# A change to a kernel

A Trainium2 kernel in raw Bass. Each change is traced through the code before it is run; then its result is given, and at the end why.

## The inputs

From the reference program:

~~~python
kernel_name = 'mk_adj_resnorm_d2_adj_r2_d921f2'
~~~

The reference program's inputs, by name, type and shape:

~~~text
x: float32 [16, 512, 128]
adj: float32 [512, 512]
L0_gnn_Wg0: float32 [128, 128]
L0_gnn_bg0: float32 [128]
L0_gnn_Wg1: float32 [128, 128]
L0_gnn_bg1: float32 [128]
L0_gnn_Wih: float32 [4, 512, 128]
L0_gnn_Whh: float32 [4, 512, 128]
L0_gnn_bih: float32 [4, 512]
L0_gnn_bhh: float32 [4, 512]
L1_gnn_W_lin: float32 [128, 128]
L1_gnn_W_val: float32 [128, 128]
L1_gnn_a: float32 [4, 32]
L1_gnn_W_out: float32 [128, 128]
L1_gnn_src: int32 [256]
L1_gnn_dst: int32 [256]
~~~

## The kernel

This version passes the check below. Parts that the changes do not touch are left out, as marked.

~~~python
import concourse.bass as bass
from concourse import mybir
from contextlib import ExitStack
B, T, D = 16, 512, 128
G = 4
ITERS = B // G
NC = T // 128
HEADS, E = 4, 256
EC = E // 128
SKIPS = 4
R, Q = 12, 43
RFULL = T - R * (Q - 1)
CUT = RFULL * Q
W = 2 * G * Q
W4 = 3 * (G // 2) * Q
EPS = 1e-5
LOG_EPS = 1e-8
SLOPE = 0.2
FAR = 3e38
GI, GF, GG, GO = range(4)
C_ID, C_MASK, C_NODE, C_NROW, C_IOTA, C_EDGE, C_ONES, C_EALL, C_END = (
    0, 128, 192, 196, 708, 964, 966, 1094, 1606)
def lstm_jobs():
    jobs = [(1, 0, s, s % 3) for s in range(6)]
    for p, chunks in ((2, 3), (3, 2), (4, 2)):
        jobs += [(p, t, k, k) for t in range(p) for k in range(chunks)]
    return jobs
LSTM = lstm_jobs()
NL = len(LSTM)
def width(job):
    return W4 if job[0] == 4 else W
def gates_of(job):
    return [GI, GG, GO] if job[1] == 0 else [GI, GG, GF, GO]
def done_before(n):
    p, t, k, _ = LSTM[n]
    if p == 1:
        return 0
    last = {2: (1, 0, 2 * k + 1), 3: (2, 1, k + 1), 4: (3, 2, 1)}[p]
    return 1 + next(m for m, j in enumerate(LSTM) if j[:3] == last)
def last_user(n):
    return next((m for m in range(n - 1, -1, -1) if LSTM[m][3] == LSTM[n][3]), None)
GATES = sum(len(gates_of(j)) for j in LSTM)
def gates_before(n):
    return sum(len(gates_of(j)) for j in LSTM[:n])
FIRST_TEXT = "X0 X1 U0 U1 W Z0 Z1 Y0 Y1 LW H0 H1"
BODY_TEXT = """
    0 X0+ 1 S0- 2 X1+ U0+ 3 A0- S1- 4 U1+ 5 A1-
    6 GX0- 7 Z0+ 8 GX1- 9 Z1+ 10 Q- 11 V-
    12 Y0+ 13 SC- 14 Y1+ 15 AB0- 16 AB1- 17 MW-
    18 O0- 19 O1- 20 T0- 21 F0- T1- 22 F1- 23 24 25
    H0+ K H1+ N0 N1
"""
LAST_TEXT = "S0- S1- A0- A1- GX0- GX1- Q- V- SC- AB0- AB1- MW- O0- O1- T0- T1- F0- F1-"
ONCE = {1: "P", 3: "E", 6: "L", 8: "LN"}
def parse(text):
    jobs = []
    for word in text.split():
        name = word.rstrip("+-")
        jobs.append((int(name) if name.isdigit() else name, word.count("+") - word.count("-")))
    return jobs
BODY = parse(BODY_TEXT)
def body(i):
    out = []
    for job, off in BODY:
        if 0 <= i + off < ITERS:
            out.append((job, i + off))
        if i == 0 and off == 0 and job in ONCE:
            out.append((ONCE[job], 0))
    return out
BEFORE = parse(FIRST_TEXT)
AFTER = [(job, ITERS + off) for job, off in parse(LAST_TEXT)]
EVERY = BEFORE + [j for i in range(ITERS) for j in body(i)] + AFTER
assert len(set(EVERY)) == len(EVERY) == ITERS * (len(BODY)) + len(ONCE) + 2
TAKES = {"W": 2, "P": 1, "E": 2, "L": 2, "LN": 1, "Q": 2, "V": 2, "SC": 1, "AB0": 1, "AB1": 1, "MW": 2}
TAKES.update({f"{name}{k}": 2 for name in "U Z Y H N GX O".split() for k in range(2)})
TAKES.update({n: len(gates_of(LSTM[n])) for n in range(NL)})
def ring():
    banks, held, at, holder = {}, {}, 0, [None] * 8
    for job in EVERY:
        if job[0] not in TAKES:
            continue
        banks[job] = [(at + n) % 8 for n in range(TAKES[job[0]])]
        at = (at + TAKES[job[0]]) % 8
        held[job] = list(dict.fromkeys(holder[n] for n in banks[job] if holder[n]))
        for n in banks[job]:
            holder[n] = job
    return banks, held
BANKS, HELD_BY = ring()
# ... lines 89 to 93 left out
READ_OUT = {"SC": ("shifted", 1, 1), "Q": ("lrelu_ready", 2, 2), "V": ("v_copied", 2, 2), "MW": ("mw_ready", 2, 2)}
# ... lines 95 to 102 left out
AHEAD = 1
DVE_LINKS = 53
def build(nc, x, adjT, consts, edge_col, edge_row, w_gnn, b_gnn0, b_gnn1, w_ih, w_hh, b_ih, b_hh,
          a_col, out):
    f32, f32r, i32 = mybir.dt.float32, mybir.dt.float32r, mybir.dt.int32
    ALU, ACT, AX = mybir.AluOpType, mybir.ActivationFunctionType, mybir.AxisListType
    HI, LO = 0, 1
    ctx = ExitStack()
    with ctx:
        def sb(name, shape, dt=f32):
            return ctx.enter_context(nc.sbuf_tensor(name, shape, dt))
        def sem(name):
            return ctx.enter_context(nc.semaphore(name))
# ... lines 116 to 129 left out
        half_c = sb("half_c", [128, 1])
# ... lines 131 to 133 left out
        buf_b = sb("buf_b", [128, 2, G, T], f32r)
        h_t = sb("h_t", [128, 2, R, G, Q], f32r)
        gates = sb("gates", [128, 3, 4, W])
        cell = sb("cell", [128, 3, W])
        rec = sb("rec", [128, 3, 2, W], f32r)
        hn = sb("hn", [128, G, T])
        res = sb("res", [128, G, NC, D])
        buf_c = sb("buf_c", [128, 2, G, T], f32r)
        buf_d = sb("buf_d", [128, 2, G, T], f32r)
        stats = sb("stats", [128, G * NC, 6])
        mv = sb("mv", [128, G * NC, 2])
        rstd = sb("rstd", [128, G * NC])
        sm = sb("sm", [16, 3, E])
        ps = ctx.enter_context(nc.psum_tensor("ps", [128, 8, 512], f32))
        names = ("ld_x0 ld_x1 ld_res0 ld_res1 ld_adj0 ld_adj1 ld_adj2 ld_adj3 ld_const ld_edge ld_ident ld_w ld_lw ld_b st_out0 st_out1 "
                 "cleared adj_hi adj_split w_hi w_split lw_hi lw_split0 lw_split1 row_sums bias_terms keyed "
                 "keys_spread ranked sorted selections dst_rows edge_adj edge_rows log_done "
                 "x_hi x_ready u_full u_hi u_ready z_full z_sum z_hi h1_ready z2_full z2_sum z2_hi z2_ready "
                 "h2_full h2_hi h2_ready gate_full gate_act cell_ready tanh_done h_hi h_ready "
                 "hn_ready n_full var_ready rstd_ready x1_norm x1_hi x1_ready gx_full gx_hi gx_ready "
                 "q_full q_scaled v_full v_copied lrelu_ready sc_full shifted exp_done attn_ready ab_full "
                 "m_ready m_hi m_split mw_full mw_hi mw_ready out_full out_ready "
                 "n_summed out_summed ones_r dve_chain").split()
        S = {n: sem(n) for n in names}
        block = ctx.enter_context(nc.Block())
        def need(eng, name, value):
            if not isinstance(value, int) or value > 0:
                eng.wait_ge(S[name], value)
        def in_order(eng, handle):
            for job, g in BEFORE + body(0):
                handle(job, g, g)
            with eng.Fori(1, ITERS - 1) as i:
                for job, off in BODY:
                    handle(job, i + off, 1 + off)
            for job, g in body(ITERS - 1) + AFTER:
                handle(job, g, g)
        def bank(job, like, n):
            return ps[:, BANKS[job, like][n], :]
        def gate_bank(job, like, g):
            return bank(job, like, gates_of(LSTM[job]).index(g))
        def flat(ap):
            return ap.rearrange("p c d -> p (c d)")
        PAIR = {f"{name}{k}": (2 * k, 2 * k + 1) for name in "X U Z Y H N S A GX T F O".split() for k in range(2)}
        def toks(hl, job, step=None):
            p, t, k, _ = job
            t = t if step is None else step
            if p == 1:
                return h_t[:, hl, 2 * k:2 * k + 2, :, :].rearrange("p r b q -> p r (b q)")
            if p == 2:
                return h_t[:, hl, 4 * k + t:4 * k + t + 3:2, :, :].rearrange("p r b q -> p r (b q)")
            if p == 3:
                return h_t[:, hl, 6 * k + t:6 * k + t + 4:3, :, :].rearrange("p r b q -> p r (b q)")
            h = G // 2
            return h_t[:, hl, t:t + 9:4, h * k:h * k + h, :].rearrange("p r b q -> p r (b q)")
        def cols(ap, job):
            n = 3 if job[0] == 4 else 2
            return ap[:, 0:width(job)].rearrange("p (r c) -> p r c", r=n)
        def pieces(b):
            for r0, r1, c0, c1, q in ((0, RFULL, 0, CUT, Q), (RFULL, R, CUT, T, Q - 1)):
                yield r0, r1, slice(c0, c1), q
# ... lines 194 to 204 left out
        def C(a, b):
            return const_t[:, a - C_NODE:b - C_NODE]
        ones1 = cell[0:1, 0, 0:128]
        edge_f = sb("edge_f", [128, 4])
        small = sb("small", [128, 24])
        ones_r = rec[:, 0, HI, 0:128]
        @block.sync
        def _(sp):
            for c in range(NC):
                sp.dma_start(raw_adj[:, c, :], adjT[:, c]).then_inc(S[f"ld_adj{c}"], 16)
            def load_x(it):
                for b in range(G):
                    if G * it + b >= 2:
                        sp.wait_ge(S["x_ready"], G * it + b - 1)
                    sp.dma_start(x_in[:, b % 2, :, :], x[it, :, b]).then_inc(S[f"ld_x{b % 2}"], 16)
            load_x(0)
            sp.dma_start(lw_raw[:, 0, :, :], w_ih).then_inc(S["ld_lw"], 16)
            sp.dma_start(lw_raw[:, 1, :, :], w_hh).then_inc(S["ld_lw"], 16)
            sp.wait_ge(S["adj_split"], NC)
            sp.dma_start(const_t, consts[:, C_NODE:C_EALL]).then_inc(S["ld_const"], 16)
            for it in range(ITERS):
                if it + 1 < ITERS:
                    load_x(it + 1)
                for k in range(2):
                    pair = slice(2 * k, 2 * k + 2)
                    if it == 0:
                        sp.wait_ge(S["log_done"], 1)
                    else:
                        sp.wait_ge(S["out_ready"], 2 * (it - 1) + k + 1)
                        sp.dma_start(out[it - 1, :, pair], res[:, pair, :, :]).then_inc(S[f"st_out{k}"], 16)
                        sp.wait_ge(S[f"st_out{k}"], 16 * it)
                    sp.dma_start(res[:, pair, :, :], x[it, :, pair]).then_inc(S[f"ld_res{k}"], 16)
            for k in range(2):
                pair = slice(2 * k, 2 * k + 2)
                sp.wait_ge(S["out_ready"], 2 * (ITERS - 1) + k + 1)
                sp.dma_start(out[ITERS - 1, :, pair], res[:, pair, :, :]).then_inc(S[f"st_out{k}"], 16)
            for k in range(2):
                sp.wait_ge(S[f"st_out{k}"], 16 * ITERS)
        @block.gpsimd
        def _(pool):
            pool.memset(ones_r.bitcast(f32), 1.0).then_inc(S["ones_r"], 1)
            pool.memset(ones1, 1.0).then_inc(S["ones_r"], 1)
            pool.memset(h_t[:, :, :, :, :].bitcast(f32), 0.0).then_inc(S["cleared"], 1)
            pool.memset(half_c[:, :], -0.5).then_inc(S["cleared"], 1)
            pool.memset(eps8[:, :], LOG_EPS).then_inc(S["cleared"], 1)
            pool.memset(seg[:, :, :], 0.0).then_inc(S["cleared"], 1)
            def handle(job, i, like):
                if job in ("X0", "X1"):
                    for b in PAIR[job]:
                        pool.wait_ge(S["x_hi"], 4 * i + b + 1)
                        pool.tensor_tensor(buf_a[:, LO, b, :], flat(x_in[:, b % 2]), buf_a[:, HI, b, :].bitcast(f32),
                                           ALU.subtract).then_inc(S["x_ready"], 1)
                elif job == "K":
                    pool.wait_ge(S["h_ready"], NL * i + NL)
                    need(pool, "m_split", 2 * i)
                    for b in range(G):
                        for r0, r1, c, q in pieces(b):
                            hi, lo = (h_t[:, hl, r0:r1, b, 0:q].bitcast(f32) for hl in (HI, LO))
                            pool.tensor_tensor(hn[:, b, c].rearrange("p (r q) -> p r q", q=q), hi, lo, ALU.add)\
                                .then_inc(S["hn_ready"], 1)
                elif job == "LW":
                    pool.wait_ge(S["lw_hi"], 2)
                    pool.tensor_tensor(wl_s[:, LO, 1, :, :], lw_raw[:, 1, :, :], wl_s[:, HI, 1, :, :].bitcast(f32),
                                       ALU.subtract).then_inc(S["lw_split1"], 1)
                elif job in ("S0", "S1", "T0", "T1"):
                    k = int(job[1])
                    pool.wait_ge(S["var_ready"], 4 * i + 2 * (job[0] == "T") + k + 1)
                    r = rstd[:, 8 * k:8 * k + 8]
                    pool.tensor_tensor(r, r, half_c[:, 0:1].broadcast_to([128, 8]), ALU.pow)\
                        .then_inc(S["rstd_ready"], 1)
                elif job in ("A0", "A1"):
                    for b in PAIR[job]:
                        pool.wait_ge(S["x1_hi"], 4 * i + b + 1)
                        pool.tensor_tensor(buf_c[:, LO, b, :], flat(res[:, b]), buf_c[:, HI, b, :].bitcast(f32),
                                           ALU.subtract).then_inc(S["x1_ready"], 1)
                elif job in ("AB0", "AB1"):
                    k = int(job[2])
                    pool.wait_ge(S["m_hi"], 2 * i + k + 1)
                    pool.tensor_tensor(buf_c[:, LO, k, :], hn[:, 2 + k, :], buf_c[:, HI, k, :].bitcast(f32),
                                       ALU.subtract).then_inc(S["m_split"], 1)
            in_order(pool, handle)
        @block.scalar
        def _(act):
            act.dma_start(w_raw, w_gnn).then_inc(S["ld_w"], 16)
            act.dma_start(b1_t[0:1, :], b_gnn1).then_inc(S["ld_b"], 16)
            act.dma_start(small[:, 0:1], b_gnn0).then_inc(S["ld_b"], 16)
            act.dma_start(small[:, 1:2], a_col).then_inc(S["ld_b"], 16)
            act.dma_start(lbias[:, 0, :, :], b_ih).then_inc(S["ld_b"], 16)
            act.dma_start(lbias[:, 1, :, :], b_hh).then_inc(S["ld_b"], 16)
            act.dma_start(ident[:, :], consts[:, C_ID:C_ID + 128]).then_inc(S["ld_ident"], 16)
            act.dma_start(a_blk[:, :, :].rearrange("p b h -> p (b h)"),
                          consts[:, C_MASK:C_MASK + 64]).then_inc(S["ld_b"], 16)
            act.dma_start(eall[:, :, :].rearrange("p b h -> p (b h)"),
                          consts[0:16, C_EALL:C_EALL + 512]).then_inc(S["ld_ident"], 16)
            act.dma_start(edge_i, edge_col).then_inc(S["ld_edge"], 16)
            act.dma_start(edgerow_i, edge_row).then_inc(S["ld_edge"], 16)
            for c in range(NC):
                act.wait_ge(S[f"ld_adj{c}"], 16)
                act.activation(adj_s[:, HI, c, :], raw_adj[:, c, :], ACT.Copy).then_inc(S["adj_hi"], 1)
            def handle(job, i, like):
                kind = job if isinstance(job, int) else job.rstrip("01")
                if kind == "W":
                    act.wait_ge(S["ld_w"], 16)
                    act.activation(flat(wg_s[:, HI]), w_raw[:, 0:2 * D], ACT.Copy).then_inc(S["w_hi"], 1)
                    act.activation(flat(wa_s[:, HI]), w_raw[:, 2 * D:5 * D], ACT.Copy).then_inc(S["w_hi"], 1)
                elif kind == "LW":
                    act.wait_ge(S["ld_lw"], 32)
                    for m in range(2):
                        act.activation(wl_s[:, HI, m, :, :], lw_raw[:, m, :, :], ACT.Copy).then_inc(S["lw_hi"], 1)
                elif kind == "LN":
                    act.wait_ge(S["edge_rows"], 1)
                    act.activation(log_b[:, :], bank(job, like, 0)[0:16, 0:E], ACT.Ln, bias=eps8[0:16, :])\
                        .then_inc(S["log_done"], 1)
                elif kind == "X":
                    for b in PAIR[job]:
                        act.wait_ge(S[f"ld_x{b % 2}"], 32 * i + 16 * (b // 2) + 16)
                        need(act, "z2_full", 4 * i)
                        act.activation(buf_a[:, HI, b, :], flat(x_in[:, b % 2]), ACT.Copy).then_inc(S["x_hi"], 1)
                elif kind == "U":
                    for b in PAIR[job]:
# ... lines 325 to 327 left out
                    for b in PAIR[job]:
                        act.wait_ge(S["z_sum"], 4 * i + b + 1)
                        act.activation(buf_a[:, HI, b, :], bank(job, like, b % 2), ACT.Relu).then_inc(S["z_hi"], 1)
                elif kind == "Y":
                    for b in PAIR[job]:
                        act.wait_ge(S["z2_sum"], 4 * i + b + 1)
                        act.activation(buf_b[:, HI, b, :], bank(job, like, b % 2), ACT.Copy).then_inc(S["z2_hi"], 1)
                elif kind == "H":
                    for b in PAIR[job]:
                        need(act, "hn_ready", 8 * i + 2 * b - 6)
                        act.wait_ge(S["h2_full"], 4 * i + b + 1)
                        for r0, r1, c, q in pieces(b):
                            act.activation(h_t[:, HI, r0:r1, b, 0:q],
                                           bank(job, like, b % 2)[:, c].rearrange("p (r q) -> p r q", q=q),
                                           ACT.Relu).then_inc(S["h2_hi"], 1)
                elif isinstance(job, int):
                    p, _, _, s = LSTM[job]
                    w = width(LSTM[job])
                    before = last_user(job)
                    for n, g in enumerate(gates_of(LSTM[job])):
                        act.wait_ge(S["gate_full"], GATES * i + gates_before(job) + n + 1)
                        if n == 0 and before is not None:
                            act.wait_ge(S["h_ready"], NL * i + before + 1)
                        act.activation(gates[:, s, g, 0:w], gate_bank(job, like, g)[:, 0:w],
                                       ACT.Tanh if g == GG else ACT.Sigmoid,
                                       bias=lbias[:, 0, p - 1, g:g + 1]).then_inc(S["gate_act"], 1)
                    act.wait_ge(S["cell_ready"], NL * i + job + 1)
                    act.activation(gates[:, s, GG, 0:w], cell[:, s, 0:w], ACT.Tanh).then_inc(S["tanh_done"], 1)
                elif kind == "A":
                    for b in PAIR[job]:
                        act.wait_ge(S["x1_norm"], 4 * i + b + 1)
                        need(act, "out_full", 4 * i)
                        act.activation(buf_c[:, HI, b, :], flat(res[:, b]), ACT.Copy).then_inc(S["x1_hi"], 1)
                elif kind == "GX":
                    for b in PAIR[job]:
                        act.wait_ge(S["gx_full"], 4 * i + b + 1)
                        act.activation(buf_d[:, HI, b, :], bank(job, like, b % 2), ACT.Copy).then_inc(S["gx_hi"], 1)
                elif kind == "Q":
                    for k in range(2):
                        act.wait_ge(S["q_full"], 2 * i + k + 1)
                        act.activation(hn[:, k, :], bank(job, like, k), ACT.Copy, scale=SLOPE).then_inc(S["q_scaled"], 1)
                elif kind == "V":
                    for k in range(2):
                        act.wait_ge(S["v_full"], 2 * i + k + 1)
                        act.activation(hn[:, 2 + k, :], bank(job, like, k), ACT.Copy).then_inc(S["v_copied"], 1)
                elif kind == "SC":
                    act.wait_ge(S["shifted"], i + 1)
                    act.activation(sm[:, 2, :], sm[:, 0, :], ACT.Exp).then_inc(S["exp_done"], 1)
                elif kind == "AB":
                    k = int(job[2])
                    act.wait_ge(S["m_ready"], 2 * i + k + 1)
                    act.activation(buf_c[:, HI, k, :], hn[:, 2 + k, :], ACT.Copy).then_inc(S["m_hi"], 1)
                elif kind == "MW":
                    for k in range(EC):
# ... lines 382 to 385 left out
        def _(dve):
            TT, TS = dve.tensor_tensor, dve.tensor_scalar
            count = [0]
            where = [0]
            def link(ins):
                count[0] += 1
                ins.then_inc(S["dve_chain"], 1)
                dve.wait_ge(S["dve_chain"], where[0] + count[0])
# ... lines 394 to 397 left out
            def bias_terms(job):
                dve.wait_ge(S["w_hi"], 2)
                TT(flat(wg_s[:, LO]), w_raw[:, 0:2 * D], flat(wg_s[:, HI]).bitcast(f32), ALU.subtract).then_inc(S["w_split"], 1)
                TT(flat(wa_s[:, LO]), w_raw[:, 2 * D:5 * D], flat(wa_s[:, HI]).bitcast(f32), ALU.subtract)
                dve.wait_ge(S["ld_b"], 96)
                link(TT(lbias[:, 0, :, :], lbias[:, 0, :, :], lbias[:, 1, :, :], ALU.add))
                link(TS(a_blk[:, :, :], a_blk[:, :, :], small[:, 1:2], None, ALU.mult))
                dve.wait_ge(S["row_sums"], 1)
                TS(br_t[:, :], bank(job, 0, 0), small[:, 0:1], None, ALU.mult)
                link(dve.tensor_copy(b1_t[:, :], bank(job, 0, 1)[:, 0:D]))
                dve.tensor_copy(small[:, 16:17], small[:, 1:2]).then_inc(S["bias_terms"], 1)
            row = tmp[0:1, 0:E]
            key = small[:, 2:4]
            def edge_keys():
                dve.wait_ge(S["ld_edge"], 32)
                dve.wait_ge(S["ld_const"], 16)
                dve.tensor_copy(edge_f[:, :], edge_i)
                link(dve.tensor_copy(row, edgerow_i))
                for c in range(EC):
                    link(TS(key[:, c:c + 1], edge_f[:, c:c + 1], float(E), None, ALU.mult))
                    link(TT(key[:, c:c + 1], key[:, c:c + 1], C(C_EDGE + c, C_EDGE + c + 1), ALU.add))
                link(TS(row, row, float(E), None, ALU.mult))
                TT(row, row, C(C_IOTA, C_IOTA + E)[0:1, :], ALU.add).then_inc(S["keyed"], 1)
            def edge_ranks(job):
                dve.wait_ge(S["keys_spread"], 1)
                rank = small[:, 4:6]
                for c in range(EC):
                    link(TS(tmp[:, 0:E], bank(job, 0, 0)[:, 0:E], key[:, c:c + 1], None, ALU.is_lt))
                    link(dve.reduce_sum(rank[:, c:c + 1], tmp[:, 0:E], AX.X))
                    link(TS(perm[:, c, :], C(C_IOTA, C_IOTA + E), rank[:, c:c + 1], None, ALU.is_equal))
                for k in range(4):
                    link(TS(spread[:, k, :], C(C_ONES, C_ONES + 128), edge_f[:, k:k + 1], None, ALU.mult))
                dve.tensor_copy(small[:, 17:18], small[:, 1:2]).then_inc(S["ranked"], 1)
# ... lines 431 to 448 left out
            def edge_adj(job):
                for c in range(EC):
                    dve.wait_ge(S["dst_rows"], 1 + c)
                    link(TT(tmp[:, 0:T], bank(job, 0, c), sel_s[:, c, :].bitcast(f32), ALU.mult))
                    link(dve.reduce_sum(small[:, 10 + c:11 + c], tmp[:, 0:T], AX.X))
                    link(TS(spread_adj[:, c, 0:16], C(C_ONES, C_ONES + 16), small[:, 10 + c:11 + c], None, ALU.mult))
                dve.tensor_copy(small[:, 19:20], small[:, 1:2]).then_inc(S["edge_adj"], 1)
            def handle(job, i, like):
# ... lines 457 to 474 left out
                elif kind == "Z":
# ... lines 476 to 479 left out
                    for b in PAIR[job]:
                        dve.wait_ge(S["z_hi"], 4 * i + b + 1)
                        dve.scalar_tensor_tensor(buf_a[:, LO, b, :], bank(job, like, b % 2), 0.0,
                                                 buf_a[:, HI, b, :].bitcast(f32),
                                                 ALU.max, ALU.subtract).then_inc(S["h1_ready"], 1)
                elif kind == "Y":
                    for b in PAIR[job]:
                        dve.wait_ge(S["z2_full"], 4 * i + b + 1)
                        v = bank(job, like, b % 2).rearrange("p (c h) -> p c h", h=D)
                        TT(v, v, b1_t[:, :].unsqueeze(1).broadcast_to([128, NC, D]), ALU.add).then_inc(S["z2_sum"], 1)
                    for b in PAIR[job]:
                        dve.wait_ge(S["z2_hi"], 4 * i + b + 1)
                        TT(buf_b[:, LO, b, :], bank(job, like, b % 2), buf_b[:, HI, b, :].bitcast(f32),
                           ALU.subtract).then_inc(S["z2_ready"], 1)
                elif kind == "H":
                    for b in PAIR[job]:
                        dve.wait_ge(S["h2_hi"], 8 * i + 2 * b + 2)
                        for r0, r1, c, q in pieces(b):
                            dve.scalar_tensor_tensor(h_t[:, LO, r0:r1, b, 0:q],
                                                     bank(job, like, b % 2)[:, c].rearrange("p (r q) -> p r q", q=q),
                                                     0.0, h_t[:, HI, r0:r1, b, 0:q].bitcast(f32),
                                                     ALU.max, ALU.subtract).then_inc(S["h2_ready"], 1)
                elif isinstance(job, int):
                    p, t, k, s = LSTM[job]
# ... lines 504 to 508 left out
                    if t == 0:
                        TT(c, g[:, GI, :], g[:, GG, :], ALU.mult).then_inc(S["cell_ready"], 1)
                    else:
                        TT(g[:, GI, :], g[:, GI, :], g[:, GG, :], ALU.mult)
                        dve.wait_ge(S["gate_act"], acts + 3)
                        link(TT(c, g[:, GF, :], c, ALU.mult))
                        TT(c, c, g[:, GI, :], ALU.add).then_inc(S["cell_ready"], 1)
                    dve.wait_ge(S["tanh_done"], NL * i + job + 1)
                    if t == p - 1:
                        hi, lo = (toks(hl, LSTM[job]) for hl in (HI, LO))
                    else:
                        hi, lo = (cols(rec[:, s, hl, :], LSTM[job]) for hl in (HI, LO))
                    h, o, tanh_c = (cols(gates[:, s, n, :], LSTM[job]) for n in (GF, GO, GG))
                    link(TT(h, o, tanh_c, ALU.mult))
                    dve.tensor_copy(hi, h).then_inc(S["h_hi"], 1)
                    dve.wait_ge(S["h_hi"], NL * i + job + 1)
                    TT(lo, h, hi.bitcast(f32), ALU.subtract).then_inc(S["h_ready"], 1)
                elif kind == "N":
                    k = int(job[1])
                    dve.wait_ge(S[f"ld_res{k}"], 16 * i + 16)
                    for b in PAIR[job]:
                        dve.wait_ge(S["n_full"], 4 * i + b + 1)
                        ins = TT(flat(res[:, b]), flat(res[:, b]), bank(job, like, b % 2), ALU.add)
                    ins.then_inc(S["n_summed"], 1)
                elif kind in ("S", "T"):
                    k = int(job[1])
                    if kind == "S":
                        dve.wait_ge(S["n_summed"], 2 * i + k + 1)
                    else:
                        dve.wait_ge(S["out_summed"], 2 * i + 2)
                    for m in range(8 * k, 8 * k + 8):
                        ins = dve.bn_stats(stats[:, m, :], res[:, m // NC, m % NC, :])
                    link(ins)
                    dve.tensor_copy(small[:, 20 + k:21 + k], stats[:, 0, 0:1])
                    for m in range(8 * k, 8 * k + 8):
                        ins = dve.bn_aggr(mv[:, m, :], stats[:, m, :])
                    link(ins)
                    TS(rstd[:, 8 * k:8 * k + 8], mv[:, 8 * k:8 * k + 8, 1], EPS, None, ALU.add).then_inc(S["var_ready"], 1)
                elif kind in ("A", "F"):
                    k = int(job[1])
                    dve.wait_ge(S["rstd_ready"], 4 * i + 2 * (kind == "F") + k + 1)
                    for m in range(8 * k, 8 * k + 8):
                        v = res[:, m // NC, m % NC, :]
                        ins = TS(v, v, mv[:, m, 0:1], rstd[:, m:m + 1], ALU.subtract, ALU.mult)
                        if kind == "A" and m % NC == NC - 1:
                            ins.then_inc(S["x1_norm"], 1)
                    if kind == "F":
                        ins.then_inc(S["out_ready"], 1)
                elif kind == "GX":
                    for b in PAIR[job]:
                        dve.wait_ge(S["gx_hi"], 4 * i + b + 1)
                        TT(buf_d[:, LO, b, :], bank(job, like, b % 2), buf_d[:, HI, b, :].bitcast(f32),
                           ALU.subtract).then_inc(S["gx_ready"], 1)
                elif kind == "Q":
                    for k in range(2):
                        dve.wait_ge(S["q_scaled"], 2 * i + k + 1)
                        TT(hn[:, k, :], hn[:, k, :], bank(job, like, k), ALU.max).then_inc(S["lrelu_ready"], 1)
                elif kind == "SC":
                    dve.wait_ge(S["sc_full"], i + 1)
# ... lines 568 to 570 left out
                    link(dve.tensor_tensor_scan(s2[:, ::-1], seg[:, 3, ::-1], s1[:, ::-1], 0.0, ALU.add, ALU.max))
                    TT(s0, s0, s2, ALU.subtract).then_inc(S["shifted"], 1)
                    dve.wait_ge(S["exp_done"], i + 1)
                    link(dve.tensor_tensor_scan(s1, seg[:, 0, :], s2, 0.0, ALU.mult, ALU.add))
                    link(dve.tensor_tensor_scan(s0[:, ::-1], seg[:, 1, ::-1], s1[:, ::-1], 0.0, ALU.mult, ALU.max))
                    link(dve.reciprocal(s0, s0))
                    TT(s0, s0, s2, ALU.mult).then_inc(S["attn_ready"], 1)
                elif kind == "AB":
                    k = int(job[2])
                    dve.wait_ge(S["ab_full"], 2 * i + k + 1)
                    dve.wait_ge(S["v_copied"], 2 * i + 2)
                    TT(hn[:, 2 + k, :], hn[:, 2 + k, :], bank(job, like, 0), ALU.mult).then_inc(S["m_ready"], 1)
                elif kind == "MW":
                    for k in range(EC):
                        dve.wait_ge(S["mw_hi"], 2 * i + k + 1)
                        TT(buf_c[:, LO, 2 + k, :], bank(job, like, k), buf_c[:, HI, 2 + k, :].bitcast(f32),
                           ALU.subtract).then_inc(S["mw_ready"], 1)
                elif kind == "O":
                    for n, c in enumerate(PAIR[job]):
                        dve.wait_ge(S["out_full"], 4 * i + c + 1)
                        ins = TT(res[:, :, c, :], res[:, :, c, :],
                                 bank(job, like, n).rearrange("p (b d) -> p b d", b=G), ALU.add)
                    ins.then_inc(S["out_summed"], 1)
            for job, g in BEFORE:
                handle(job, g, g)
# ... lines 596 to 609 left out
        def _(pe):
            mm = pe.matmul
            def exact3(o, l, r, start, stop):
                mm(o, l[HI], r[HI], start=start, stop=False)
                mm(o, l[HI], r[LO], start=False, stop=False)
                return mm(o, l[LO], r[HI], start=False, stop=stop)
            def handle(job, i, like):
# ... lines 617 to 619 left out
                for before, g in HELD_BY[job, like]:
                    name, per, n = READ_OUT[before]
                    pe.wait_ge(S[name], per * (i + g - like) + n if per else n)
                if kind == "W":
                    pe.wait_ge(S["ones_r"], 2)
                    for c in range(NC):
                        for hl in (HI, LO):
# ... lines 627 to 672 left out
                elif kind == "Y":
                    for b in PAIR[job]:
                        pe.wait_ge(S["h1_ready"], 4 * i + b + 1)
                        for c in range(NC):
                            m = exact3(bank(job, like, b % 2)[:, c * 128:(c + 1) * 128],
# ... lines 678 to 680 left out
                elif isinstance(job, int):
                    p, t, k, s = LSTM[job]
                    if job == 0:
                        if like == 0:
                            pe.wait_ge(S["lw_split0"], 1)
                            pe.wait_ge(S["lw_split1"], 1)
                        pe.wait_ge(S["h2_ready"], 8 * i + 8)
                    wi, wh = ([[wl_s[:, hl, m, p - 1, g * D:(g + 1) * D] for hl in (HI, LO)] for g in range(4)]
                              for m in range(2))
# ... lines 690 to 692 left out
                    def products(w, r, made, first, last):
                        if made is not None:
                            pe.wait_ge(S["h_hi"], made)
                        for g in todo[:AHEAD]:
                            mm(o[g], w[g][HI], r[HI], start=first, stop=False)
                            mm(o[g], w[g][LO], r[HI], start=False, stop=False)
                        if made is not None:
                            pe.wait_ge(S["h_ready"], made)
                        for n, g in enumerate(todo):
                            if n >= AHEAD:
                                mm(o[g], w[g][HI], r[HI], start=first, stop=False)
                                mm(o[g], w[g][LO], r[HI], start=False, stop=False)
                            m = mm(o[g], w[g][HI], r[LO], start=False, stop=last)
                            if last:
                                m.then_inc(S["gate_full"], 1)
                    if p == 1:
                        for g in todo:
                            exact3(o[g], wi[g], tok, True, True).then_inc(S["gate_full"], 1)
                    else:
                        products(wi, tok, NL * i + done_before(job) if t == 0 else None, True, t == 0)
                    if t:
                        products(wh, [cols(rec[:, s, hl, :], LSTM[job]) for hl in (HI, LO)],
                                 NL * i + last_user(job) + 1, False, True)
                elif kind == "N":
                    pe.wait_ge(S["hn_ready"], 8 * i + 4 * int(job[1]) + 4)
                    for b in PAIR[job]:
                        for c in range(NC):
                            cc = slice(c * 128, (c + 1) * 128)
                            m = pe.transpose(bank(job, like, b % 2)[:, cc], hn[:, b, cc], ident[:, :])
                        m.then_inc(S["n_full"], 1)
                elif kind == "GX":
                    for b in PAIR[job]:
                        pe.wait_ge(S["x1_ready"], 4 * i + b + 1)
                        for c in range(NC):
                            for hl in (HI, LO):
                                m = mm(bank(job, like, b % 2), buf_c[:, hl, b, c * 128:(c + 1) * 128], sel_g[:, c, :],
                                       start=(c == 0 and hl == HI), stop=(c == NC - 1 and hl == LO))
                        m.then_inc(S["gx_full"], 1)
                elif kind in ("Q", "V"):
                    n = int(kind == "V")
                    pe.wait_ge(S["gx_ready"], 4 * i + 4)
                    for k in range(2):
                        exact3(bank(job, like, k).rearrange("p (b e) -> p b e", b=2), [wa_s[:, hl, n, :] for hl in (HI, LO)],
                               [buf_d[:, hl, 2 * k:2 * k + 2, n * E:(n + 1) * E] for hl in (HI, LO)], True, True)\
                            .then_inc(S["v_full" if n else "q_full"], 1)
                elif kind == "SC":
                    pe.wait_ge(S["lrelu_ready"], 2 * i + 2)
                    for b in range(G):
                        m = mm(bank(job, like, 0)[0:16, 0:E], a_blk[:, b, :], hn[:, b // 2, (b % 2) * E:(b % 2 + 1) * E],
                               start=(b == 0), stop=(b == G - 1))
                    m.then_inc(S["sc_full"], 1)
                elif kind == "AB":
                    k = int(job[2])
                    pe.wait_ge(S["attn_ready"], i + 1)
                    for b in range(2):
                        m = mm(bank(job, like, 0)[:, b * E:(b + 1) * E], eall[:, 2 * k + b, :], sm[:, 0, :], start=True, stop=True)
                    m.then_inc(S["ab_full"], 1)
                elif kind == "MW":
                    pe.wait_ge(S["m_split"], 2 * i + 2)
                    for ec in range(EC):
                        for b in range(G):
# ... lines 754 to 767 left out
def kernel(x, adj, L0_gnn_Wg0, L0_gnn_bg0, L0_gnn_Wg1, L0_gnn_bg1, L0_gnn_Wih, L0_gnn_Whh, L0_gnn_bih,
# ... lines 769 to 772 left out
    order = np.concatenate([np.arange(r, T, R) for r in range(R)])
# ... lines 774 to 785 left out
    X = np.asarray(x)[:, order, :].reshape(ITERS, G, NC, 128, D).transpose(0, 3, 1, 2, 4)
    A = np.asarray(adj)[order][:, order].T.reshape(NC, 128, T).transpose(1, 0, 2)
# ... lines 788 to 797 left out
        "b_gnn0": np.asarray(L0_gnn_bg0)[:, None], "b_gnn1": np.asarray(L0_gnn_bg1)[None, :],
        "w_ih": gate_cols(L0_gnn_Wih), "w_hh": gate_cols(L0_gnn_Whh),
        "b_ih": bias(L0_gnn_bih), "b_hh": bias(L0_gnn_bhh),
        "a_col": np.asarray(L1_gnn_a).reshape(D, 1),
    }
    arrays = {k: np.ascontiguousarray(v) for k, v in arrays.items()}
    nc = bacc.Bacc("TRN2", target_bir_lowering=False, num_devices=1)
    args = {k: nc.dram_tensor(k, v.shape, mybir.dt.from_np(v.dtype), kind="ExternalInput").ap()
            for k, v in arrays.items()}
    out = nc.dram_tensor("out", (ITERS, 128, G, NC, D), mybir.dt.float32, kind="ExternalOutput").ap()
    build(nc, out=out, **args)
    r = run_bass_kernel_spmd(nc, [arrays], core_ids=[0])
    y = r.results[0]["out"].transpose(0, 2, 3, 1, 4).reshape(B, T, D)
    return np.ascontiguousarray(y[:, place, :])
~~~

## The check

Each version is built for the chip and then run in the instruction-level simulator with its race detector on. The run must end, and the outputs must be finite and agree with the reference within bounds. A version can fail by a data race, a semaphore race, a deadlock, NaN or inf, wrong values, a read of memory that it has not written, or a refusal by the build. The simulator fills memory that was never written with NaN and refuses most reads of bytes that still belong to an earlier tile.

## Change 1, to the kernel above

~~~diff
--- before.py
+++ after.py
@@ -51,7 +51,21 @@
     H0+ K H1+ N0 N1
 """
 LAST_TEXT = "S0- S1- A0- A1- GX0- GX1- Q- V- SC- AB0- AB1- MW- O0- O1- T0- T1- F0- F1-"
-ONCE = {1: "P", 3: "E", 6: "L", 8: "LN"}
+BODY0_TEXT = """
+    0 X0+ 1 P 2 X1+ U0+ 3 E 4 U1+ 5
+    6 L 7 Z0+ 8 LN 9 Z1+ 10 11
+    12 Y0+ 13 14 Y1+ 15 16 17
+    18 19 20 21 22 23 24 25
+    H0+ K H1+ N0 N1
+"""
+BODY3_TEXT = """
+    0 1 S0- 2 3 A0- S1- 4 5 A1-
+    6 GX0- 7 8 GX1- 9 10 Q- 11 V-
+    12 13 SC- 14 15 AB0- 16 AB1- 17 MW-
+    18 O0- 19 O1- 20 T0- 21 F0- T1- 22 F1- 23 24 25
+    K N0 N1
+"""
+ONCE = ("P", "E", "L", "LN")
 def parse(text):
     jobs = []
     for word in text.split():
@@ -60,13 +74,8 @@
     return jobs
 BODY = parse(BODY_TEXT)
 def body(i):
-    out = []
-    for job, off in BODY:
-        if 0 <= i + off < ITERS:
-            out.append((job, i + off))
-        if i == 0 and off == 0 and job in ONCE:
-            out.append((ONCE[job], 0))
-    return out
+    order = parse(BODY0_TEXT) if i == 0 else parse(BODY3_TEXT) if i == ITERS - 1 else BODY
+    return [(job, i + off if job not in ONCE else 0) for job, off in order]
 BEFORE = parse(FIRST_TEXT)
 AFTER = [(job, ITERS + off) for job, off in parse(LAST_TEXT)]
 EVERY = BEFORE + [j for i in range(ITERS) for j in body(i)] + AFTER
@@ -140,17 +149,17 @@
         res = sb("res", [128, G, NC, D])
         buf_c = sb("buf_c", [128, 2, G, T], f32r)
         buf_d = sb("buf_d", [128, 2, G, T], f32r)
-        stats = sb("stats", [128, G * NC, 6])
-        mv = sb("mv", [128, G * NC, 2])
-        rstd = sb("rstd", [128, G * NC])
+        stats = sb("stats", [128, G, NC, 6])
+        mv = sb("mv", [128, G, NC, 2])
+        rstd = sb("rstd", [128, G, NC])
         sm = sb("sm", [16, 3, E])
         ps = ctx.enter_context(nc.psum_tensor("ps", [128, 8, 512], f32))
-        names = ("ld_x0 ld_x1 ld_res0 ld_res1 ld_adj0 ld_adj1 ld_adj2 ld_adj3 ld_const ld_edge ld_ident ld_w ld_lw ld_b st_out0 st_out1 "
+        names = ("ld_x0 ld_x1 ld_res0 ld_res1 ld_adj0 ld_adj1 ld_adj2 ld_adj3 ld_const ld_edge ld_ident ld_w ld_lw ld_b st_out "
                  "cleared adj_hi adj_split w_hi w_split lw_hi lw_split0 lw_split1 row_sums bias_terms keyed "
                  "keys_spread ranked sorted selections dst_rows edge_adj edge_rows log_done "
                  "x_hi x_ready u_full u_hi u_ready z_full z_sum z_hi h1_ready z2_full z2_sum z2_hi z2_ready "
                  "h2_full h2_hi h2_ready gate_full gate_act cell_ready tanh_done h_hi h_ready "
-                 "hn_ready n_full var_ready rstd_ready x1_norm x1_hi x1_ready gx_full gx_hi gx_ready "
+                 "hn_ready0 hn_ready1 n_full var_ready rstd_ready x1_norm x1_hi x1_ready gx_full gx_hi gx_ready "
                  "q_full q_scaled v_full v_copied lrelu_ready sc_full shifted exp_done attn_ready ab_full "
                  "m_ready m_hi m_split mw_full mw_hi mw_ready out_full out_ready "
                  "n_summed out_summed ones_r dve_chain").split()
@@ -169,6 +178,18 @@
                 handle(job, g, g)
         def bank(job, like, n):
             return ps[:, BANKS[job, like][n], :]
+        def part(ap, job):
+            two = slice(2 * int(job[1]), 2 * int(job[1]) + 2)
+            return ap[:, two, :] if job[0] in "SA" else ap[:, :, two]
+        def tiles(job):
+            two = (2 * int(job[1]), 2 * int(job[1]) + 1)
+            return [(b, c) for b in two for c in range(NC)] if job[0] in "SA" else [(b, c) for b in range(G) for c in two]
+        def to_node_order(eng, k):
+            for b in (2 * k, 2 * k + 1):
+                for r0, r1, c, q in pieces(b):
+                    hi, lo = (h_t[:, hl, r0:r1, b, 0:q].bitcast(f32) for hl in (HI, LO))
+                    eng.tensor_tensor(hn[:, b, c].rearrange("p (r q) -> p r q", q=q), hi, lo, ALU.add)\
+                        .then_inc(S[f"hn_ready{k}"], 1)
         def gate_bank(job, like, g):
             return bank(job, like, gates_of(LSTM[job]).index(g))
         def flat(ap):
@@ -217,6 +238,10 @@
                     if G * it + b >= 2:
                         sp.wait_ge(S["x_ready"], G * it + b - 1)
                     sp.dma_start(x_in[:, b % 2, :, :], x[it, :, b]).then_inc(S[f"ld_x{b % 2}"], 16)
+            def store(it):
+                for c in range(NC):
+                    sp.wait_ge(S["out_ready"], 2 * it + c // 2 + 1)
+                    sp.dma_start(out[it, :, c], res[:, :, c, :]).then_inc(S["st_out"], 16)
             load_x(0)
             sp.dma_start(lw_raw[:, 0, :, :], w_ih).then_inc(S["ld_lw"], 16)
             sp.dma_start(lw_raw[:, 1, :, :], w_hh).then_inc(S["ld_lw"], 16)
@@ -225,21 +250,16 @@
             for it in range(ITERS):
                 if it + 1 < ITERS:
                     load_x(it + 1)
+                if it == 0:
+                    sp.wait_ge(S["log_done"], 1)
+                else:
+                    store(it - 1)
+                    sp.wait_ge(S["st_out"], 16 * NC * it)
                 for k in range(2):
                     pair = slice(2 * k, 2 * k + 2)
-                    if it == 0:
-                        sp.wait_ge(S["log_done"], 1)
-                    else:
-                        sp.wait_ge(S["out_ready"], 2 * (it - 1) + k + 1)
-                        sp.dma_start(out[it - 1, :, pair], res[:, pair, :, :]).then_inc(S[f"st_out{k}"], 16)
-                        sp.wait_ge(S[f"st_out{k}"], 16 * it)
                     sp.dma_start(res[:, pair, :, :], x[it, :, pair]).then_inc(S[f"ld_res{k}"], 16)
-            for k in range(2):
-                pair = slice(2 * k, 2 * k + 2)
-                sp.wait_ge(S["out_ready"], 2 * (ITERS - 1) + k + 1)
-                sp.dma_start(out[ITERS - 1, :, pair], res[:, pair, :, :]).then_inc(S[f"st_out{k}"], 16)
-            for k in range(2):
-                sp.wait_ge(S[f"st_out{k}"], 16 * ITERS)
+            store(ITERS - 1)
+            sp.wait_ge(S["st_out"], 16 * NC * ITERS)
         @block.gpsimd
         def _(pool):
             pool.memset(ones_r.bitcast(f32), 1.0).then_inc(S["ones_r"], 1)
@@ -257,11 +277,7 @@
                 elif job == "K":
                     pool.wait_ge(S["h_ready"], NL * i + NL)
                     need(pool, "m_split", 2 * i)
-                    for b in range(G):
-                        for r0, r1, c, q in pieces(b):
-                            hi, lo = (h_t[:, hl, r0:r1, b, 0:q].bitcast(f32) for hl in (HI, LO))
-                            pool.tensor_tensor(hn[:, b, c].rearrange("p (r q) -> p r q", q=q), hi, lo, ALU.add)\
-                                .then_inc(S["hn_ready"], 1)
+                    to_node_order(pool, 1)
                 elif job == "LW":
                     pool.wait_ge(S["lw_hi"], 2)
                     pool.tensor_tensor(wl_s[:, LO, 1, :, :], lw_raw[:, 1, :, :], wl_s[:, HI, 1, :, :].bitcast(f32),
@@ -269,9 +285,11 @@
                 elif job in ("S0", "S1", "T0", "T1"):
                     k = int(job[1])
                     pool.wait_ge(S["var_ready"], 4 * i + 2 * (job[0] == "T") + k + 1)
-                    r = rstd[:, 8 * k:8 * k + 8]
-                    pool.tensor_tensor(r, r, half_c[:, 0:1].broadcast_to([128, 8]), ALU.pow)\
+                    r = part(rstd, job)
+                    pool.tensor_tensor(r, r, half_c[:, 0:1].broadcast_to([128, 8]).rearrange("p (a b) -> p a b", b=r.shape[2]), ALU.pow)\
                         .then_inc(S["rstd_ready"], 1)
+                elif like == ITERS - 1 and job in ("A0", "A1", "AB0", "AB1"):
+                    pass
                 elif job in ("A0", "A1"):
                     for b in PAIR[job]:
                         pool.wait_ge(S["x1_hi"], 4 * i + b + 1)
@@ -334,7 +352,7 @@
                         act.activation(buf_b[:, HI, b, :], bank(job, like, b % 2), ACT.Copy).then_inc(S["z2_hi"], 1)
                 elif kind == "H":
                     for b in PAIR[job]:
-                        need(act, "hn_ready", 8 * i + 2 * b - 6)
+                        need(act, f"hn_ready{b // 2}", 4 * i + 2 * (b % 2) - 2)
                         act.wait_ge(S["h2_full"], 4 * i + b + 1)
                         for r0, r1, c, q in pieces(b):
                             act.activation(h_t[:, HI, r0:r1, b, 0:q],
@@ -523,6 +541,10 @@
                     dve.tensor_copy(hi, h).then_inc(S["h_hi"], 1)
                     dve.wait_ge(S["h_hi"], NL * i + job + 1)
                     TT(lo, h, hi.bitcast(f32), ALU.subtract).then_inc(S["h_ready"], 1)
+                elif kind == "K":
+                    dve.wait_ge(S["h_ready"], NL * i + NL)
+                    need(dve, "m_split", 2 * i)
+                    to_node_order(dve, 0)
                 elif kind == "N":
                     k = int(job[1])
                     dve.wait_ge(S[f"ld_res{k}"], 16 * i + 16)
@@ -535,25 +557,30 @@
                     if kind == "S":
                         dve.wait_ge(S["n_summed"], 2 * i + k + 1)
                     else:
-                        dve.wait_ge(S["out_summed"], 2 * i + 2)
-                    for m in range(8 * k, 8 * k + 8):
-                        ins = dve.bn_stats(stats[:, m, :], res[:, m // NC, m % NC, :])
+                        dve.wait_ge(S["out_summed"], 2 * i + k + 1)
+                    for b, c in tiles(job):
+                        ins = dve.bn_stats(stats[:, b, c, :], res[:, b, c, :])
                     link(ins)
-                    dve.tensor_copy(small[:, 20 + k:21 + k], stats[:, 0, 0:1])
-                    for m in range(8 * k, 8 * k + 8):
-                        ins = dve.bn_aggr(mv[:, m, :], stats[:, m, :])
+                    dve.tensor_copy(small[:, 20 + k:21 + k], small[:, 1:2])
+                    for b, c in tiles(job):
+                        ins = dve.bn_aggr(mv[:, b, c, :], stats[:, b, c, :])
                     link(ins)
-                    TS(rstd[:, 8 * k:8 * k + 8], mv[:, 8 * k:8 * k + 8, 1], EPS, None, ALU.add).then_inc(S["var_ready"], 1)
+                    TS(part(rstd, job), part(mv[:, :, :, 1], job), EPS, None, ALU.add).then_inc(S["var_ready"], 1)
                 elif kind in ("A", "F"):
                     k = int(job[1])
                     dve.wait_ge(S["rstd_ready"], 4 * i + 2 * (kind == "F") + k + 1)
-                    for m in range(8 * k, 8 * k + 8):
-                        v = res[:, m // NC, m % NC, :]
-                        ins = TS(v, v, mv[:, m, 0:1], rstd[:, m:m + 1], ALU.subtract, ALU.mult)
-                        if kind == "A" and m % NC == NC - 1:
+                    for b, c in tiles(job):
+                        v = res[:, b, c, :]
+                        ins = TS(v, v, mv[:, b, c, 0:1], rstd[:, b, c:c + 1], ALU.subtract, ALU.mult)
+                        if kind == "A" and c == NC - 1:
                             ins.then_inc(S["x1_norm"], 1)
                     if kind == "F":
                         ins.then_inc(S["out_ready"], 1)
+                    elif like == ITERS - 1:
+                        for b in PAIR[job]:
+                            dve.wait_ge(S["x1_hi"], 4 * i + b + 1)
+                            TT(buf_c[:, LO, b, :], flat(res[:, b]), buf_c[:, HI, b, :].bitcast(f32),
+                               ALU.subtract).then_inc(S["x1_ready"], 1)
                 elif kind == "GX":
                     for b in PAIR[job]:
                         dve.wait_ge(S["gx_hi"], 4 * i + b + 1)
@@ -580,6 +607,10 @@
                     dve.wait_ge(S["ab_full"], 2 * i + k + 1)
                     dve.wait_ge(S["v_copied"], 2 * i + 2)
                     TT(hn[:, 2 + k, :], hn[:, 2 + k, :], bank(job, like, 0), ALU.mult).then_inc(S["m_ready"], 1)
+                    if like == ITERS - 1:
+                        dve.wait_ge(S["m_hi"], 2 * i + k + 1)
+                        TT(buf_c[:, LO, k, :], hn[:, 2 + k, :], buf_c[:, HI, k, :].bitcast(f32),
+                           ALU.subtract).then_inc(S["m_split"], 1)
                 elif kind == "MW":
                     for k in range(EC):
                         dve.wait_ge(S["mw_hi"], 2 * i + k + 1)
@@ -714,7 +745,7 @@
                         products(wh, [cols(rec[:, s, hl, :], LSTM[job]) for hl in (HI, LO)],
                                  NL * i + last_user(job) + 1, False, True)
                 elif kind == "N":
-                    pe.wait_ge(S["hn_ready"], 8 * i + 4 * int(job[1]) + 4)
+                    pe.wait_ge(S[f"hn_ready{job[1]}"], 4 * i + 4)
                     for b in PAIR[job]:
                         for c in range(NC):
                             cc = slice(c * 128, (c + 1) * 128)
@@ -804,8 +835,8 @@
     nc = bacc.Bacc("TRN2", target_bir_lowering=False, num_devices=1)
     args = {k: nc.dram_tensor(k, v.shape, mybir.dt.from_np(v.dtype), kind="ExternalInput").ap()
             for k, v in arrays.items()}
-    out = nc.dram_tensor("out", (ITERS, 128, G, NC, D), mybir.dt.float32, kind="ExternalOutput").ap()
+    out = nc.dram_tensor("out", (ITERS, 128, NC, G, D), mybir.dt.float32, kind="ExternalOutput").ap()
     build(nc, out=out, **args)
     r = run_bass_kernel_spmd(nc, [arrays], core_ids=[0])
-    y = r.results[0]["out"].transpose(0, 2, 3, 1, 4).reshape(B, T, D)
+    y = r.results[0]["out"].transpose(0, 3, 2, 1, 4).reshape(B, T, D)
     return np.ascontiguousarray(y[:, place, :])
~~~

### Trace

1. The hunks in order.
   - `BODY0_TEXT`/`BODY3_TEXT` replace the filter in `body(i)`; `ONCE` becomes a tuple.
   - `stats`, `mv`, `rstd` become 4-, 4- and 3-dimensional with the same bytes.
   - `st_out0/1` merge into `st_out`; `hn_ready` splits into `hn_ready0/1`.
   - `part`, `tiles` and `to_node_order` are added.
   - `sync`: `store` writes four chunks per iteration.
   - `gpsimd`: `K` does half 1 only; `rstd` power uses `part`; the last A and AB are skipped.
   - `scalar`: `H` waits on the split semaphore.
   - `vector`: a new `K` does half 0; S/T/A/F are re-indexed; `T` waits `2 * i + k + 1`; the last A and AB do their own subtract.
   - `tensor`: `N` waits `hn_ready{k}`. The host layout of `out` is permuted.

2. Job orders. The old `body(0)` kept offsets 0 and +1 and put P after 1, E after 3, L after 6, LN after 8. `BODY0_TEXT` gives `0 X0+ 1 P 2 X1+ U0+ 3 E 4 U1+ 5 6 L 7 Z0+ 8 LN 9 Z1+`, the same sequence. `BODY3_TEXT` is `BODY` without the plus jobs, also the same. The end of `body(0)` is H0 of iteration 1, K of 0, H1 of 1, N0 and N1 of 0. The `EVERY` assertion and the bank ring therefore keep their results.

3. Stores. Do four transfers on one `st_out` allow an early pass? The only waits are 64·it, with 64·it increments issued in total by then. The Trainium skill's DMA page warns that a shared semaphore can pass on another transfer's partial increments; here the value requires every increment of every issued transfer, so it cannot. Both `res` reloads follow that wait. `out_ready` at 2·it + c//2 + 1 gives 1, 1, 2, 2 for iteration 0, and F0 covers chunks 0 and 1. The `out` shape `(ITERS, 128, NC, G, D)` and `transpose(0, 3, 2, 1, 4)` yield iteration, G, NC, 128, D, which matches the reshape.

4. Statistics. S0 tiles are b 0,1 with all c; T0 tiles are all b with c 0,1. `part` gives [128,2,4] for S and [128,4,2] for T, each of 8 elements, and the broadcast half constant is split with b = 4 or 2. O0 adds chunks 0 and 1, so `out_summed` 2i+1 is enough for T0. The new `small[:, 1:2]` source was loaded under `ld_b` long before. F0 reads only columns c 0,1 of `mv` and `rstd`, and T1 writes c 2,3, so they are disjoint.

5. Last A and AB. `like == ITERS - 1` is 3 only for `AFTER` jobs; `body(3)` hands S0-style jobs like = 2, and the loop passes 0, 1 or 2. On the vector queue, A emits both `x1_norm` increments, then waits `x1_hi`; scalar's A needs only `x1_norm` and an older `out_full`. AB emits `m_ready`, then waits `m_hi` from scalar's AB. Neither pair forms a cycle, and gpsimd's `pass` leaves a single producer.

6. `hn_ready` values. Each half makes 2 batches × 2 pieces = 4 increments per iteration. Scalar's H at i=1 asks for `4 * i + 2 * (b % 2) - 2`: b=0 gives 2 on `hn_ready0`, b=1 gives 4, b=2 gives 2 on `hn_ready1`, b=3 gives 4. At i=0 the values are −2 and 0, which `need` skips. PE's N asks 4i+4. The numbers are sound.

7. Who now produces `hn_ready0`, and where in its queue? `to_node_order(dve, 0)` runs in the vector queue at job K. Does anything the vector engine does before K(0) depend on K(0)? The order from step 2 puts H0 of iteration 1 directly before K of iteration 0.
   - Vector H0(1), b=0: `dve.wait_ge(S["h2_hi"], 8 * i + 2 * b + 2)` needs 10.
   - `h2_hi` comes from scalar's H alone: iteration 0 gives 4 batches × 2 pieces = 8. The values 9 and 10 come from scalar H0(1), b=0.
   - Scalar H0(1), b=0 first runs `need(act, f"hn_ready{b // 2}", ...)`, which is `hn_ready0 >= 2`.
   - `hn_ready0` is incremented only in `to_node_order` with k = 0, which only the vector K calls. K(0) is its first execution, behind H0(1).
   So vector waits for scalar, and scalar waits for a vector instruction queued later.

8. Did the old code avoid this? There K for all four batches sat on gpsimd, whose handler has no H branch, so gpsimd reached K(0) as soon as `h_ready` hit 26. The vector wait in H0(1) was then satisfiable. The move of half 0 closes the loop; half 1 would not, because H1 follows K.

9. Could the vector engine use another order? Its loop after `for job, g in BEFORE` is left out, but the diff changes nothing there, and the old vector handler showed no K branch that would have given a reason for a special order. The printed `BODY0_TEXT` and `BODY_TEXT` both say `H0+ K H1+`. The skill describes VectorE's queue as strict FIFO, and a blocked wait holds what follows it. Even if iteration 0 escaped, the steady loop has the same H0(i+1) before K(i): `h2_hi` 8i+10 needs `hn_ready0` 4i+2, and only K(i) supplies it.

10. Is there an earlier failure? Before H0(1) the vector queue runs jobs whose code is unchanged, and none of the new operands (tile views, `rstd` power) has been reached; as built they look legal in shape and dtype. No unordered access appears on the way. The forecast is a stop near the end of the first iteration: vector on `h2_hi >= 10`, scalar on `hn_ready0 >= 2`, with tensor's N0 starved behind them. It holds on every schedule, so it ranks first.

Verdict before the run: it deadlocks (chance of passing: 5 in 100).

### Result

The version deadlocked.

~~~text
DeadlockException: Deadlock detected!
simulate(): machine quiescent with 34 timeline(s) still parked — deadlock:
  core 0 I-178: parked on SemWait { wait: SyncWait { sync_type: semaphore, id: 134, ant_name: Some("x_hi"), wait_mode: sem_ge_reg, wait_value: None, wait_reg: Some("Pool_tmp_175") }, receive_overhead_ns: 35 }
  core 0 I-2082: parked on SemWait { wait: SyncWait { sync_type: semaphore, id: 148, ant_name: Some("h2_hi"), wait_mode: sem_ge_imm, wait_value: Some(10), wait_reg: None }, receive_overhead_ns: 7 }
  core 0 I-4459: parked on SemWait { wait: SyncWait { sync_type: semaphore, id: 156, ant_name: Some("hn_ready0"), wait_mode: sem_ge_imm, wait_value: Some(4), wait_reg: None }, receive_overhead_ns: 29 }
[cut]
~~~

## Trying a fix

Step 7 found this fault, and step 9 its repeat in the loop. I-2082 is vector's `h2_hi` 10 in H0(1); I-4459 is tensor's `hn_ready0` 4 in N0(0). Scalar's wait is in the cut part. K must precede H0+ in both orders.

~~~diff
--- before.py
+++ after.py
@@ -49,5 +49,5 @@
     12 Y0+ 13 SC- 14 Y1+ 15 AB0- 16 AB1- 17 MW-
     18 O0- 19 O1- 20 T0- 21 F0- T1- 22 F1- 23 24 25
-    H0+ K H1+ N0 N1
+    K H0+ H1+ N0 N1
 """
 LAST_TEXT = "S0- S1- A0- A1- GX0- GX1- Q- V- SC- AB0- AB1- MW- O0- O1- T0- T1- F0- F1-"
@@ -57,5 +57,5 @@
     12 Y0+ 13 14 Y1+ 15 16 17
     18 19 20 21 22 23 24 25
-    H0+ K H1+ N0 N1
+    K H0+ H1+ N0 N1
 """
 BODY3_TEXT = """
~~~

Vector K(i) now waits only for `h_ready` and older `m_split` increments, then supplies `hn_ready0` before H0(i+1) needs scalar. K has no entry in `TAKES`, so banks and counts stay; it contains no `link`. The risk left is a fault in the last iteration or the strided stores, which the deadlock hid, or a different vector order in the left-out loop. The printed waits favor a pass. Chance of passing: 87 in 100.

The patched version passed the check.

The run confirms that placing `K` ahead of `H0+` removes the deadlock and that no further fault shows in the simulator; the patched version was not run on a chip. The patch cures the fault: half 0 stays on vector and the rest of the change stands. It gives up no working order of these two jobs on vector: vector's H0 of the next iteration waits for scalar's H0, and that one needs `hn_ready0` from `K`. Both edits were run together, so neither is proven alone.

## Why change 1 failed

The deciding rule, from code and message: a wait must not depend on an instruction queued behind it. Before the change gpsimd ran all of `K` and has no H branch, so the same order `H0+ K H1+` was harmless.

A chip would hang too: the Trainium skill calls VectorE's queue strict FIFO and names unsatisfiable semaphore waits as a cause of hangs (not run).

The trace in hindsight. The forecast before the run was right, and step 7 decided it. One sentence of step 5 is too wide: `like == ITERS - 1` is 3 only for `AFTER` jobs among A and AB, since `body(3)` also hands `like` = 3 to its jobs of offset 0, such as K and N0. Nothing rests on this, because the new branches test only A and AB.

Step 9 leaned on left-out lines, the vector loop after `for job, g in BEFORE`. The stop, and the cure by reordering alone, support its reading that vector follows the printed order.

The failing run stopped before it could test the doubts closed in steps 3 to 5. The patched version keeps those lines and passes, which supports the closures in the simulator.

To carry over. When work moves from one engine to another, walk the receiving engine's queue: every wait ahead of the moved work must be satisfiable without the increments that this work has yet to make, including through another engine's wait. The moved work's own waits must likewise not need anything queued behind it.
